# A change to a kernel

A Trainium2 kernel in raw Bass. Each change is traced through the code before it is run; then its result is given, and at the end why.

## The inputs

The reference program's inputs, by name, type and shape:

~~~text
L0_attn_x: float32 [2, 1024, 128]
L0_attn_W_qkv: float32 [384, 128]
L0_attn_b_qkv: float32 [384]
L0_ffn_gate_w: float32 [8, 128]
L0_ffn_experts_gate_up: float32 [8, 352, 128]
L0_ffn_experts_down: float32 [8, 128, 176]
L0_ffn_shared_gate_w: float32 [352, 128]
L0_ffn_shared_up_w: float32 [352, 128]
L0_ffn_shared_down_w: float32 [128, 352]
L0_ffn_shared_expert_gate_w: float32 [1, 128]
L1_attn_wq: float32 [128, 128]
L1_attn_wk: float32 [128, 128]
L1_attn_wv: float32 [128, 128]
L1_attn_wo: float32 [128, 128]
L1_ffn_ln_g: float32 [128]
L1_ffn_ln_b: float32 [128]
L1_ffn_wq: float32 [128, 128]
L1_ffn_wk: float32 [128, 128]
L1_ffn_wv: float32 [128, 128]
L1_ffn_wo: float32 [128, 128]
L1_ffn_gate_w: float32 [8, 128]
L1_ffn_w1: float32 [8, 128, 512]
L1_ffn_b1: float32 [8, 512]
L1_ffn_w2: float32 [8, 512, 128]
L1_ffn_b2: float32 [8, 128]
L2_attn_Wq: float32 [128, 128]
L2_attn_Wk: float32 [128, 128]
L2_attn_Wv: float32 [128, 128]
L2_attn_Wo: float32 [128, 128]
L2_ffn_W_fc: float32 [512, 128]
L2_ffn_ln_w: float32 [512]
L2_ffn_ln_b: float32 [512]
L2_ffn_W_proj: float32 [128, 512]
L3_attn_q_w: float32 [128, 128]
L3_attn_q_b: float32 [128]
L3_attn_k_w: float32 [128, 128]
L3_attn_k_b: float32 [128]
L3_attn_v_w: float32 [128, 128]
L3_attn_v_b: float32 [128]
L3_attn_o_w: float32 [128, 128]
L3_attn_o_b: float32 [128]
L3_attn_ln1_w: float32 [128]
L3_attn_ln1_b: float32 [128]
L3_attn_ln2_w: float32 [128]
L3_attn_ln2_b: float32 [128]
L3_attn_dec_w: float32 [128, 16]
L3_attn_dec_b: float32 [16]
L3_attn_f1_w: float32 [128, 512]
L3_attn_f1_b: float32 [512]
L3_attn_f2_w: float32 [512, 128]
L3_attn_f2_b: float32 [128]
L3_ffn_w1: float32 [512, 128]
L3_ffn_b1: float32 [512]
L3_ffn_w2: float32 [128, 512]
L3_ffn_b2: float32 [128]
~~~

## The kernel

This version passes the check below. Parts that the changes do not touch are left out, as marked.

~~~python
import struct
from collections import namedtuple
from contextlib import ExitStack
import concourse.bass as bass
from concourse import mybir
F32 = mybir.dt.float32
BF16 = mybir.dt.bfloat16
ACT = mybir.ActivationFunctionType
ALU = mybir.AluOpType
AXX = mybir.AxisListType.X
P = 128
D = 128
BATCH, SEQ = 2, 1024
TOKENS = BATCH * SEQ
TILES = TOKENS // P
CHUNK = 512
CHUNKS = TOKENS // CHUNK
TPC = CHUNK // P
# ... lines 19 to 23 left out
PAIRS = WAYS // 2
TAIL = INTER - P
FF = 512
FT = FF // P
TP = 0
# ... lines 29 to 35 left out
    def settle(self, eng, ins):
        self.done(ins)
        eng.wait_ge(self.sem, self.base + self.n)
# ... lines 39 to 41 left out
def macaron(nc, a, out):
    with ExitStack() as ctx:
# ... lines 44 to 47 left out
        def sems(tag, names):
            return Sems(nc, tag, names)
        ps = ctx.enter_context(nc.psum_tensor("ps", [P, 8, 512], F32))[:, :, :]
        x = sb("x", [P, TILES * D])
        xnT = sb("xnT", [P, TOKENS])
        res = sb("res", [P, TILES * D])
        xn = sb("xn", [P, 2, TPC, D])
# ... lines 55 to 58 left out
        shift = sb("shift", [P, CHUNKS, TPC])
        rstd = sb("rstd", [P, CHUNKS, TPC])
        rstd1 = sb("rstd1", [P, CHUNKS, TPC])
# ... lines 62 to 66 left out
        ones = sb("ones", [P, P])
# ... lines 68 to 94 left out
        class Carve:
            def __init__(self):
                self.at = 0
            def __call__(self, n, dt=F32):
                words = n if dt == F32 else n // 2
                view = arena[:, self.at:self.at + words]
                self.at += words
                assert self.at <= ARENA, self.at
                return view if dt == F32 else view.bitcast(dt)
# ... lines 104 to 112 left out
        def col(name, k=0):
            return cols[:, col_at[name] + k:col_at[name] + k + 1]
# ... lines 115 to 118 left out
        def norm_stats(dve, s, t, src, g):
            b = g % CHUNKS
            for n in range(TPC):
                last = nc.vector.bn_stats(stat[:, b, n, :], src(n))
            t.settle(dve, last)
            for n in range(TPC):
                last = nc.vector.bn_aggr(mv[:, b, n, :], stat[:, b, n, :])
            last.then_inc(s.stats, 1)
        def norm_apply(dve, s, src, dst, g):
            b = g % CHUNKS
            dve.wait_ge(s.rstd, g + 1)
            for n in range(TPC):
                last = nc.vector.tensor_scalar(dst(n), src(n), mv[:, b, n, 0:1],
                                               rstd[:, b, n:n + 1], ALU.subtract, ALU.mult)
            return last
        def norm_chunk(dve, s, t, rows_of, ch, g0=0, k0=0):
# ... lines 135 to 153 left out
        def x_rows(ch):
            return lambda n: x[:, ch * CHUNK + n * D:ch * CHUNK + (n + 1) * D]
        def res_rows(ch):
            return lambda n: res[:, ch * CHUNK + n * D:ch * CHUNK + (n + 1) * D]
# ... lines 158 to 160 left out
        def ahead_apply(dve, s, g, after, turned=CHUNKS):
# ... lines 162 to 165 left out
        def norm_gpsimd(pool, s, t, g, double=False):
            if g == 0:
                pool.sem_inc(s.rstd, 1)
                return
            rstd_gpsimd(pool, s, t, g, double)
# ... lines 171 to 184 left out
        def norm_tensor(pe, s, k, bank=TP):
            pe.wait_ge(s.xn, k + 1)
            if k:
                pe.wait_ge(s.xT, k)
            for n in range(TPC):
                last = nc.tensor.transpose(ps[:, bank, n * P:(n + 1) * P], xn[:, k % 2, n, :],
                                           ident[:, :])
            last.then_inc(s.tp, 1)
# ... lines 193 to 195 left out
        RING, FIRST_UP, Y_BANK, GATE = 5, 1, 6, 7
        LAG, HID_RING = 10, 13
        GROUPS = ((0, 1), (1, CHUNKS))
        def moe(tag, after):
# ... lines 200 to 202 left out
            sg = c(3 * CHUNK).rearrange("p (n t) -> p n t", n=3)
# ... lines 204 to 207 left out
            ex = c(TILES * 9).rearrange("p (n e) -> p n e", e=9)
# ... lines 209 to 214 left out
            wd = dram(f"{tag}_w", [CHUNKS, 9, CHUNK])
# ... lines 216 to 237 left out
            def tensor(pe):
                def up(n):
# ... lines 240 to 251 left out
                def down(n):
                    ch, i = divmod(n, ALL_HID)
                    if n == 0:
                        pe.wait_ge(s.shift, 2)
                    if i == 0 and ch:
                        pe.wait_ge(s.ycopy, ch)
                    pe.wait_ge(s.hw, n + 1)
                    nc.tensor.matmul(ps[:, Y_BANK, :], moe_dn[:, i * D:(i + 1) * D],
                                     hid[:, n % HID_RING, :], start=i == 0, stop=i == ALL_HID - 1)\
                        .then_inc(s.dn, 1)
# ... lines 262 to 276 left out
                def turn_logits(g):
                    first, end = GROUPS[g]
                    pe.wait_ge(s.gcopy, end)
                    bank = GATE if g == 0 else Y_BANK
# ... lines 281 to 319 left out
            def scalar(act):
                def copy_turned(ch):
                    act.wait_ge(s.tp, ch + 1)
                    nc.scalar.activation(xnT[:, ch * CHUNK:(ch + 1) * CHUNK], ps[:, TP, :], ACT.Copy)\
                        .then_inc(s.xT, 1)
# ... lines 325 to 375 left out
            def vector(dve):
                t = Tally(s.vec)
                def gating(g):
# ... lines 379 to 381 left out
                    bank = GATE if g == 0 else Y_BANK
# ... lines 383 to 398 left out
                    low = lower.rearrange("p (e f) -> p e f", e=8).unsqueeze(1).to_broadcast([P, m, 8, 8])
# ... lines 400 to 430 left out
                def add(ch):
# ... lines 432 to 460 left out
        def attention(tag, after, hd, full, rope, scale, double):
# ... lines 462 to 695 left out
            def tensor(pe):
                def project(ch, side):
# ... lines 698 to 700 left out
                    banks = proj_banks(ch, side)
# ... lines 702 to 765 left out
                def out_project(ch, n):
# ... lines 767 to 863 left out
                if double:
                    pe.wait_ge(s.x, CHUNKS)
                    xf = xnT.rearrange("p (m t) -> p m t", m=2)
                    def up(e):
                        for f in range(FT):
                            if e:
                                pe.wait_ge(s.gel, 4 * (e - 1) + f + 1)
                            nc.tensor.matmul(ps[:, 2 + f, 0:2 * P], w1[:, e * FF + f * P:e * FF + (f + 1) * P],
                                             xf[:, :, e * P:(e + 1) * P], start=True, stop=True)\
                                .then_inc(s.up, 1)
                    def dn(e):
# ... lines 875 to 892 left out
            def scalar(act):
                act.sem_inc(s.ex, 3)
                act.sem_inc(s.ocp, 1)
                def copy_turned(ch):
                    act.wait_ge(s.tp, ch + 1)
                    t = slice(ch * CHUNK, (ch + 1) * CHUNK)
                    if double:
                        nc.scalar.activation(xnT[:, t], ps[:, TURNED, :], ACT.Identity,
                                             bias=col("ln_b"), scale=col("ln_g")).then_inc(s.xT, 1)
                    else:
                        nc.scalar.activation(xnT[:, t], ps[:, TURNED, :], ACT.Copy).then_inc(s.xT, 1)
# ... lines 904 to 984 left out
                if double:
                    for e in range(EXPERTS):
                        for f in range(FT):
# ... lines 988 to 990 left out
                            nc.scalar.activation(hT2[:, e % 2, f, :], ps[:, 2 + f, 0:2 * P], ACT.Gelu,
                                                 bias=col("b1_l1", FT * e + f)).then_inc(s.gel, 1)
# ... lines 993 to 1064 left out
            def vector(dve):
# ... lines 1066 to 1078 left out
                def rotate(ch, side):
                    tt = slice((ch % 2) * CHUNK, (ch % 2 + 1) * CHUNK)
                    m = ch % 2
                    b0, b1 = proj_banks(ch, side)
# ... lines 1083 to 1168 left out
            return dict(early=table, sync=sync, tensor=tensor, scalar=scalar, gpsimd=gpsimd, vector=vector,
                        sems=s)
        hid2 = sb("hid2", [P, 2 * FT * 2 * P])
        def retention(tag, after):
# ... lines 1173 to 1186 left out
            HEADS = 4 * GROUP
# ... lines 1188 to 1196 left out
            def sync(sp):
                for dst, name in ((tab, "r0_tab"), (blocks, "same"), (one_of, "one_of"),
                                  (place, "place")):
                    sp.dma_start(dst, a[name]).then_inc(s.tab, 16)
# ... lines 1201 to 1292 left out
            def scalar(act):
                def copy_turned(ch):
                    act.wait_ge(s.tp, ch + 1)
                    nc.scalar.activation(xnT[:, ch * CHUNK:(ch + 1) * CHUNK], ps[:, TP, :], ACT.Copy)\
                        .then_inc(s.xT, 1)
# ... lines 1298 to 1309 left out
                def single_heads(w):
# ... lines 1311 to 1314 left out
                    for j in range(GROUP):
                        h = GROUP * g + j
                        last = nc.scalar.activation(qz[:, w % 3, j, :],
                                                    qT[:, ch * CHUNK:(ch + 1) * CHUNK], ACT.Identity,
                                                    bias=one_of[:, HEADS:HEADS + 1],
# ... lines 1320 to 1337 left out
            def vector(dve):
                t = Tally(s.vec)
                norm_chunk(dve, s, t, x_rows, 0)
                for ch in range(CHUNKS):
                    if ch + 1 < CHUNKS:
                        norm_chunk(dve, s, t, x_rows, ch + 1)
                    tt = slice((ch % 2) * CHUNK, (ch % 2 + 1) * CHUNK)
# ... lines 1345 to 1377 left out
                def add(ch):
# ... lines 1379 to 1399 left out
        def ternary_mlp(tag, after):
# ... lines 1401 to 1403 left out
            hT = c(2 * FF).rearrange("p (n f) -> p n f", n=2)
# ... lines 1405 to 1409 left out
            def tensor(pe):
                def up(n):
                    if n >= 2:
                        pe.wait_ge(s.gel, n - 1)
                    nc.tensor.matmul(ps[:, 1 + n % 2, :], xnT[:, n * P:(n + 1) * P], w2fc[:, :],
                                     start=True, stop=True).then_inc(s.up, 1)
                def turn(n):
                    pe.wait_ge(s.hn, n + 1)
                    if n >= 2:
                        pe.wait_ge(s.hT, n - 1)
# ... lines 1420 to 1423 left out
                def down(n):
                    pe.wait_ge(s.hT, n + 1)
                    if n >= 2 * TPC:
                        pe.wait_ge(s.x, n // TPC - 1)
                    for f in range(FT):
                        last = nc.tensor.matmul(ps[:, 5 + n // TPC % 2, n % TPC * P:(n % TPC + 1) * P],
                                                hT[:, n % 2, f * P:(f + 1) * P], w2pj[:, f, :],
                                                start=f == 0, stop=f == FT - 1)
                    last.then_inc(s.y, 1)
                norm_tensor(pe, s, 0)
                norm_tensor(pe, s, 1)
                for n in range(TILES + 3):
                    if n % TPC == 0 and n // TPC + 2 < CHUNKS:
                        norm_tensor(pe, s, n // TPC + 2)
                    if n < TILES:
                        pe.wait_ge(s.xT, n // TPC + 1)
# ... lines 1440 to 1444 left out
            def scalar(act):
                def copy_turned(ch):
                    act.wait_ge(s.tp, ch + 1)
                    nc.scalar.activation(xnT[:, ch * CHUNK:(ch + 1) * CHUNK], ps[:, TP, :], ACT.Copy)\
                        .then_inc(s.xT, 1)
                copy_turned(0)
                copy_turned(1)
                for n in range(TILES + 2):
                    if n % TPC == 0 and n // TPC + 2 < CHUNKS:
                        copy_turned(n // TPC + 2)
                    if n < TILES:
                        act.wait_ge(s.up, n + 1)
                        if n >= 2:
                            act.wait_ge(s.hn, n - 1)
                        nc.scalar.activation(hh[:, n % 2, :], ps[:, 1 + n % 2, :], ACT.Gelu)\
                            .then_inc(s.gel, 1)
                    if n >= 2:
# ... lines 1462 to 1470 left out
                        last.then_inc(s.hT, 1)
# ... lines 1472 to 1484 left out
            def vector(dve):
# ... lines 1486 to 1488 left out
                for n in range(TILES + 1):
                    if n % TPC == 0 and n // TPC + 2 < CHUNKS:
                        norm_chunk(dve, s, t, x_rows, n // TPC + 2)
                    if n < TILES:
                        k = n % 2
                        dve.wait_ge(s.gel, n + 1)
# ... lines 1495 to 1509 left out
            def add(dve, ch):
                dve.wait_ge(s.y, TPC * (ch + 1))
                r = slice(ch * CHUNK, (ch + 1) * CHUNK)
                nc.vector.scalar_tensor_tensor(x[:, r], ps[:, 5 + ch % 2, :], 0.5, x[:, r],
                                               ALU.mult, ALU.add).then_inc(s.x, 1)
            return dict(tensor=tensor, scalar=scalar, gpsimd=gpsimd, vector=vector, sems=s)
        def mlp_tensor(pe, s, w_in, w_out, b_row, hT):
            def up(ch):
                for f in range(FT):
                    if ch:
                        pe.wait_ge(s.gel, 4 * (ch - 1) + f + 1)
                    nc.tensor.matmul(ps[:, 1 + f, :], w_in[:, f * P:(f + 1) * P],
                                     xnT[:, ch * CHUNK:(ch + 1) * CHUNK], start=True, stop=True)\
                        .then_inc(s.up, 1)
            def down(ch):
                pe.wait_ge(s.gel, 4 * ch + 4)
                if ch >= 2:
                    pe.wait_ge(s.x, ch - 1)
                for n in range(TPC):
                    at = ps[:, 5 + ch % 2, n * P:(n + 1) * P]
                    for f in range(FT):
                        nc.tensor.matmul(at, hT[:, ch % 2, f, n * P:(n + 1) * P], w_out[:, f, :],
                                         start=f == 0, stop=False)
                    last = nc.tensor.matmul(at, ones[0:1, :], row(b_row), start=False, stop=True)
                last.then_inc(s.y, 1)
            norm_tensor(pe, s, 0)
            for ch in range(CHUNKS + 1):
                if ch + 1 < CHUNKS:
                    norm_tensor(pe, s, ch + 1)
                if ch < CHUNKS:
                    pe.wait_ge(s.xT, ch + 1)
                    up(ch)
                if ch:
                    down(ch - 1)
        def mlp_gelu(act, s, hT, bias_name, ch):
            for f in range(FT):
                act.wait_ge(s.up, 4 * ch + f + 1)
                if ch >= 2:
# ... lines 1548 to 1554 stand in the diff
            def tensor(pe):
                mlp_tensor(pe, s, w3a, w3b, ROW_L3B2, hT)
            def scalar(act):
                for ch in range(CHUNKS + 1):
                    if ch < CHUNKS:
                        act.wait_ge(s.tp, ch + 1)
                        nc.scalar.activation(xnT[:, ch * CHUNK:(ch + 1) * CHUNK], ps[:, TP, :],
                                             ACT.Copy).then_inc(s.xT, 1)
                    if ch:
                        mlp_gelu(act, s, hT, "l3w_b1", ch - 1)
# ... lines 1565 to 1570 left out
            def vector(dve):
                t = Tally(s.vec)
                norm_chunk(dve, s, t, x_rows, 0)
                norm_chunk(dve, s, t, x_rows, 1)
                for ch in range(CHUNKS):
                    if ch + 2 < CHUNKS:
                        norm_chunk(dve, s, t, x_rows, ch + 2)
                    dve.wait_ge(s.y, ch + 1)
                    r = slice(ch * CHUNK, (ch + 1) * CHUNK)
                    nc.vector.scalar_tensor_tensor(x[:, r], ps[:, 5 + ch % 2, :], 0.5,
                                                   x[:, r], ALU.mult, ALU.add).then_inc(s.x, 1)
                    if ch == 2:
# ... lines 1583 to 1641 stand in the diff
                        pe.wait_ge(s.oT, 1)
                    for h in range(2):
                        nc.tensor.matmul(ps[:, (4 if e < 8 else 6) + h, :], w,
                                         fw[:, n % 3, h * CHUNK:(h + 1) * CHUNK],
                                         start=e in (0, 8), stop=False, skip_group_check=True)
                    pe.wait_ge(s.bq, n + 1)
                    for h in range(2):
                        last = nc.tensor.matmul(ps[:, (4 if e < 8 else 6) + h, :], w,
# ... lines 1650 to 1720 stand in the diff
                        last = nc.scalar.activation(res_rows(ch)(n), x_rows(ch)(n), ACT.Identity,
# ... lines 1722 to 1738 stand in the diff
                    outer_gpsimd(pool, s, t, ch)
                    pool.wait_ge(s.rstd1, ch + 1)
                    t.settle(pool, nc.gpsimd.tensor_tensor(shift[:, ch, :], mv[:, ch, :, 0], rstd1[:, ch, :],
# ... lines 1742 to 1781 stand in the diff
                    if item:
                        v = 8 * b + item - 1
                        src = ps[:, 2 * (v % 2):2 * (v % 2) + 2, :].rearrange("p b t -> p (b t)")
                        dve.wait_ge(s.vps, v + 1)
                        nc.vector.scalar_tensor_tensor(src, src, col("l3_vb", item - 1), phk[:, bb],
                                                       ALU.add, ALU.mult).then_inc(s.kv, 1)
                        dve.wait_ge(s.kv, v + 1)
                    else:
                        src = phk[:, bb]
                    if n >= 3:
                        dve.wait_ge(s.acc, n - 2)
                    nc.vector.tensor_tensor_scan(fw[:, n % 3, :], lam[:, bb], src, 0.0,
                                                 ALU.mult, ALU.add).then_inc(s.fw, 1)
                    nc.vector.tensor_tensor_scan(
                        bw[:, n % 3, 0:SEQ - 1][:, ::-1], src[:, 1:SEQ][:, ::-1],
                        lam[:, b * SEQ + 1:(b + 1) * SEQ][:, ::-1], 0.0, ALU.add, ALU.mult)\
                        .then_inc(s.bw, 1)
                def denominators(b):
                    bb = slice(b * SEQ, (b + 1) * SEQ)
                    dve.wait_ge(s.acc, 9 * b + 1)
                    nc.vector.tensor_scalar(oT[:, bb], ps[:, 6:8, :].rearrange("p b t -> p (b t)"),
# ... lines 1803 to 1846 stand in the diff
        gam = cw(8)
        def boot_sync(sp):
            for dst, name in ((x, "x"), (ident, "ident"), (masks, "masks"), (lower, "lower"),
                              (cols[:, 0:n_cols - 4], "cols"), (rows[0:1, :], "rows"), (raw_fc, "fc2"),
                              (raw_pj, "pj2"), (raw_a, "w13"), (raw_b, "w23")):
                sp.dma_start(dst, a[name]).then_inc(boot.const, 16)
            for dst, name in ((moe_gate, "gate0"), (moe_up, "up0"), (moe_dn, "down0")):
                sp.dma_start(dst, a[name]).then_inc(moe_sem, 16)
        NBOOT = 160
        def boot_gpsimd(pool):
            pool.wait_ge(boot.bw, 1)
# ... lines 1858 to 1875 left out
        def boot_vector(dve):
            t = Tally(boot.vec)
            dve.wait_ge(boot.const, NBOOT)
            nc.vector.memset(neghalf[:, :], -0.5).then_inc(boot.bw, 1)
# ... lines 1880 to 1915 left out
            ahead_apply(dve, boot, 0, "single", 0)
        ROOT8 = 1.0 / 8.0 ** 0.5
        layers = [
            (moe, ("m0",)),
            (retention, ("a0",)),
            (moe, ("m1",)),
            (attention, ("f1", 4, True, None, 0.5, True)),
            (attention, ("a1", 8, False, "r1", ROOT8, False)),
            (attention, ("f2", 4, True, None, 0.5, True)),
# ... lines 1925 to 1931 stand in the diff
        last_sems = sems("final", "out")
        def finish_sync(sp):
            sp.dma_start(out.rearrange("(n p) d -> p n d", p=P),
                         x.rearrange("p (n d) -> p n d", d=D)).then_inc(last_sems.out, 16)
            sp.wait_ge(last_sems.out, 16)
        def run(part, ahead=None):
            loaded = [nc.alloc_semaphore(name=f"{ahead}_loaded")] if ahead in WEIGHTS else []
            def sync(sp):
                if "early" in part:
                    part["early"](sp)
                if loaded:
                    total = load_projections(sp, loaded[0], ahead)
                if "sync" in part:
                    part["sync"](sp)
                if loaded:
                    sp.wait_ge(loaded[0], total)
# ... lines 1948 to 1958 left out
            nc.clear_and_free_semaphores(list(part["sems"]) + loaded)
            nc.all_engine_barrier()
        run(dict(sync=boot_sync, tensor=boot_tensor, scalar=boot_scalar, vector=boot_vector,
                 gpsimd=boot_gpsimd, sems=boot))
        for n, (make, args) in enumerate(layers):
            after = None
            if n + 1 < len(layers):
                double = layers[n + 1][0] is lion or layers[n + 1][1][-1] is True
                after = "outer" if double else "single"
            run(make(args[0], after, *args[1:]), layers[n + 1][1][0] if after else None)
        run(dict(sync=finish_sync, sems=last_sems))
def _layout(i):
# ... lines 1971 to 1984 left out
    dn = np.asarray(i["L0_ffn_experts_down"])
    sg, su, sd = (np.asarray(i["L0_ffn_shared_" + n + "_w"]) for n in ("gate", "up", "down"))
# ... lines 1987 to 1989 left out
    up = np.zeros((UPS_, P, D), f)
    down = np.zeros((P, PAIRS * 3, D), f)
# ... lines 1992 to 2036 left out
    for k, by in (("1", by8), ("2", by8), ("f", by4)):
        o["wq" + k], o["wk" + k] = c(o["wq" + k][:, by]), c(o["wk" + k][:, by])
    o["w1_1"] = c(np.asarray(i["L1_ffn_w1"]).transpose(1, 0, 2)).reshape(D, EXPERTS * FF)
    o["w2_1"] = c(np.asarray(i["L1_ffn_w2"]).reshape(EXPERTS, FT, P, D).transpose(2, 0, 1, 3))\
        .reshape(P, EXPERTS * FT * D)
    o["fc2"] = T(i["L2_ffn_W_fc"])
    o["pj2"] = c(np.asarray(i["L2_ffn_W_proj"]).T.reshape(FT, P, D).transpose(1, 0, 2)).reshape(P, FF)
    o["w13"] = T(i["L3_ffn_w1"])
    o["w23"] = c(np.asarray(i["L3_ffn_w2"]).T.reshape(FT, P, D).transpose(1, 0, 2)).reshape(P, FF)
    o["wd3"] = c(np.asarray(i["L3_attn_dec_w"])[:, feat // hd])
# ... lines 2047 to 2053 stand in the diff
    o["sel"] = c(np.stack([same * (e_of == k)[None, :].astype(f) for k in range(8)], 1))
    b = {"b_q": bqkv[:D], "b_qs": bqkv[:D][half_perm], "b_k": bqkv[D:2 * D],
         "b_ks": bqkv[D:2 * D][half_perm], "ln_g": i["L1_ffn_ln_g"], "ln_b": i["L1_ffn_ln_b"]}
    parts = [np.asarray(b[n]).reshape(P, 1) for n in ("b_q", "b_qs", "b_k", "b_ks", "ln_g", "ln_b")]
    parts.append(np.asarray(i["L1_ffn_b1"]).reshape(EXPERTS * FT, P).T)
    for n in ("L3_ffn_b1", "L2_ffn_ln_w", "L2_ffn_ln_b", "L3_attn_f1_b"):
        parts.append(np.asarray(i[n]).reshape(FT, P).T)
    parts += [np.asarray(i[f"L3_attn_{n}_b"]).reshape(P, 1) for n in "qk"]
    parts.append(np.repeat(np.asarray(i["L3_attn_dec_b"]), 8).reshape(P, 1))
    parts.append(np.repeat(np.asarray(i["L3_attn_v_b"]).reshape(16, 8), 8, 0))
# ... lines 2064 to 2068 left out
UPS_ = 6 * PAIRS
# ... lines 2070 to 2084 left out
~~~

## The check

Each version is built for the chip and then run in the instruction-level simulator with its race detector on. The run must end, and the outputs must be finite and agree with the reference within bounds. A version can fail by a data race, a semaphore race, a deadlock, NaN or inf, wrong values, a read of memory that it has not written, or a refusal by the build. The simulator fills memory that was never written with NaN and refuses most reads of bytes that still belong to an earlier tile.

## Change 1, to the kernel above

~~~diff
--- before.py
+++ after.py
@@ -1548,7 +1548,7 @@
                     act.wait_ge(s.y, ch - 1)
                 nc.scalar.activation(hT[:, ch % 2, f, :], ps[:, 1 + f, :], ACT.Gelu,
                                      bias=col(bias_name, f)).then_inc(s.gel, 1)
-        def binary_mlp(tag, after):
+        def binary_mlp(tag, after, loads=None):
             c = Carve()
             hT = c(2 * FT * CHUNK).rearrange("p (n f t) -> p n f t", n=2, f=FT)
             s = sems(tag, "stats rstd xn tp xT vec pool up gel y x")
@@ -1583,59 +1583,82 @@
                         dve.wait_ge(s.x, 1)
                         ahead_stats(dve, s, t, CHUNKS, after)
                         ahead_apply(dve, s, CHUNKS, after)
-            return dict(tensor=tensor, scalar=scalar, gpsimd=gpsimd, vector=vector, sems=s)
+            part = dict(tensor=tensor, scalar=scalar, gpsimd=gpsimd, vector=vector, sems=s)
+            if loads:
+                part["sync"] = loads
+            return part
+        scan_weights = Carve()
+        scan_weights.at = 2 * FT * CHUNK
+        scan_sem = nc.alloc_semaphore(name="scan_weights")
+        wq3, wk3, wo3, wd3 = (scan_weights(D) for _ in range(4))
+        wv3 = scan_weights(8 * D).rearrange("p (e m) -> p e m", e=8)
+        f13 = scan_weights(FF)
+        f23 = scan_weights(FF).rearrange("p (f d) -> p f d", f=FT)
+        sel3 = scan_weights(8 * P).rearrange("p (e m) -> p e m", e=8)
+        same3 = scan_weights(P)
+        bias3 = scan_weights(2 * D).rearrange("p (k d) -> p k d", k=2)
+        SCAN_LOADS = ((wq3, "wq3"), (wk3, "wk3"), (wd3, "wd3"), (wv3, "wv3"), (same3, "same"), (sel3, "sel"),
+                      (wo3, "wo3"), (bias3, "bias3"), (f13, "f13"), (f23, "f23"))
+        def load_scan_weights(sp):
+            for dst, name in SCAN_LOADS:
+                sp.dma_start(dst, a[name]).then_inc(scan_sem, 16)
         def lion(tag, after):
             c = Carve()
-            wq, wk, wo, wd = (c(D) for _ in range(4))
-            wv = c(8 * D).rearrange("p (e m) -> p e m", e=8)
-            f1 = c(FF)
-            f2 = c(FF).rearrange("p (f d) -> p f d", f=FT)
-            sel = c(8 * P).rearrange("p (e m) -> p e m", e=8)
-            same = c(P)
+            hT = c(2 * FT * CHUNK).rearrange("p (n f t) -> p n f t", n=2, f=FT)
+            c.at = scan_weights.at
             phq = c(TOKENS)
             phk = c(TOKENS)
             lam = c(TOKENS)
-            low = c(2 * CHUNK).rearrange("p (n t) -> p n t", n=2)
+            low = c(2 * CHUNKS * CHUNK).rearrange("p (n k t) -> p n k t", n=CHUNKS, k=2)
             fw = c(3 * SEQ).rearrange("p (n t) -> p n t", n=3)
             bw = c(3 * SEQ).rearrange("p (n t) -> p n t", n=3)
             oT = c(TOKENS)
-            rowo = c(2 * D)
-            hT = c(2 * FT * CHUNK).rearrange("p (n f t) -> p n f t", n=2, f=FT)
-            s = sems(tag, "w stats rstd rstd1 shift resid xn tp xT vec pool pj mn ex vps kv fw bw fq bq acc dn oT y r up gel x")
-            def sync(sp):
-                for dst, name in ((wq, "wq3"), (wk, "wk3"), (wv, "wv3"), (wo, "wo3"), (wd, "wd3"),
-                                  (f1, "f13"), (f2, "f23"), (sel, "sel"), (same, "same")):
-                    sp.dma_start(dst, a[name]).then_inc(s.w, 16)
-                sp.dma_start(rowo[0:1, :], a["rows3"]).then_inc(s.w, 16)
-            NW = 160
+            s = sems(tag, "stats rstd rstd1 shift resid xn tp xT vec pool pj mn rl ex sg vps kv fw bw fq bq acc dn oT "
+                          "y rb r xr up gel x")
+            Q_BANK, K_BANK, D_BANK = (1, 4, 1, 4), (2, 5, 2, 5), (3, 6, 7, 3)
+            OUT_BANK, UP_BANK, DOWN_BANK = (6, 7, 4, 5), (1, 6, 7, 2), (3, 4)
             def tensor(pe):
-                pe.wait_ge(s.w, NW)
-                norm_tensor(pe, s, 0)
-                for ch in range(CHUNKS):
+                def project(ch):
                     pe.wait_ge(s.xT, ch + 1)
                     t = slice(ch * CHUNK, (ch + 1) * CHUNK)
-                    for k, w in enumerate((wq, wk, wd)):
-                        if ch:
-                            pe.wait_ge(s.ex, 3 * (ch - 1) + k + 1)
-                        nc.tensor.matmul(ps[:, 1 + k, :], w, xnT[:, t], start=True, stop=True)\
+                    for k, (w, bank) in enumerate(((wq3, Q_BANK[ch]), (wk3, K_BANK[ch]))):
+                        if ch >= 2:
+                            pe.wait_ge(s.ex, 2 * (ch - 2) + k + 1)
+                            pe.wait_ge(s.mn, 2 * (ch - 2) + k + 1)
+                        nc.tensor.matmul(ps[:, bank, :], w, xnT[:, t], start=True, stop=True)\
                             .then_inc(s.pj, 1)
-                    if ch + 1 < CHUNKS:
-                        norm_tensor(pe, s, ch + 1)
+                    if ch == 3:
+                        pe.wait_ge(s.sg, 1)
+                    nc.tensor.matmul(ps[:, D_BANK[ch], :], wd3, xnT[:, t], start=True, stop=True)\
+                        .then_inc(s.pj, 1)
                 def value(n):
                     b, e = divmod(n, 8)
+                    if n == 0:
+                        pe.wait_ge(s.xT, CHUNKS)
+                        pe.wait_ge(s.ex, 5)
+                        pe.wait_ge(s.rl, 1)
+                    if n == 1:
+                        pe.wait_ge(s.ex, 6)
+                        pe.wait_ge(s.rl, 2)
+                        pe.wait_ge(s.sg, CHUNKS)
                     if n >= 2:
                         pe.wait_ge(s.bw, (n - 2) // 8 * 9 + (n - 2) % 8 + 2)
                     for h in range(2):
                         last = nc.tensor.matmul(ps[:, 2 * (n % 2) + h, :],
-                                                wv[:, e, :],
+                                                wv3[:, e, :],
                                                 xnT[:, b * SEQ + h * CHUNK:b * SEQ + (h + 1) * CHUNK],
                                                 start=True, stop=True)
                     last.then_inc(s.vps, 1)
                 def gather(n):
                     b, item = divmod(n, 9)
                     e = item - 1 if item else 8
-                    w = sel[:, e, :] if e < 8 else same
+                    w = sel3[:, e, :] if e < 8 else same3
                     pe.wait_ge(s.fq, n + 1)
+                    if n == 0:
+                        pe.wait_ge(s.sg, 3)
+                    if n == 1:
+                        pe.wait_ge(s.ex, 8)
+                        pe.wait_ge(s.rl, 4)
                     if b and e == 8:
                         pe.wait_ge(s.dn, 1)
                     if b and e == 0:
@@ -1650,71 +1673,116 @@
                                                 bw[:, n % 3, h * CHUNK:(h + 1) * CHUNK],
                                                 start=False, stop=e in (7, 8), skip_group_check=True)
                     last.then_inc(s.acc, 1)
-                pe.wait_ge(s.ex, 3 * CHUNKS)
+                def out_project(ch):
+                    pe.wait_ge(s.oT, (1, 1, 2, 3)[ch])
+                    if ch < 2:
+                        pe.wait_ge(s.dn, 2)
+                    for n in range(TPC):
+                        t = slice(ch * CHUNK + n * P, ch * CHUNK + (n + 1) * P)
+                        last = nc.tensor.matmul(ps[:, OUT_BANK[ch], n * P:(n + 1) * P], oT[:, t], wo3,
+                                                start=True, stop=True)
+                    last.then_inc(s.y, 1)
+                def up(ch, f):
+                    if ch:
+                        pe.wait_ge(s.gel, 4 * (ch - 1) + f + 1)
+                    elif f in (1, 2):
+                        pe.wait_ge(s.r, f)
+                    elif f == 3:
+                        pe.wait_ge(s.bw, 18)
+                    if f == 0:
+                        pe.wait_ge(s.xT, CHUNKS + ch + 1)
+                    nc.tensor.matmul(ps[:, UP_BANK[f], :], f13[:, f * P:(f + 1) * P],
+                                     xnT[:, ch * CHUNK:(ch + 1) * CHUNK], start=True, stop=True)\
+                        .then_inc(s.up, 1)
+                def down(k):
+                    pe.wait_ge(s.gel, 4 * k + 4)
+                    if k == 1:
+                        pe.wait_ge(s.r, 3)
+                    if k >= 2:
+                        pe.wait_ge(s.x, k - 1)
+                    for n in range(TPC):
+                        at = ps[:, DOWN_BANK[k % 2], n * P:(n + 1) * P]
+                        for f in range(FT):
+                            last = nc.tensor.matmul(at, hT[:, k % 2, f, n * P:(n + 1) * P], f23[:, f, :],
+                                                    start=f == 0, stop=f == FT - 1)
+                    last.then_inc(s.y, 1)
+                norm_tensor(pe, s, 0)
+                pe.wait_ge(scan_sem, 16 * len(SCAN_LOADS))
+                for ch in range(CHUNKS):
+                    project(ch)
+                    if ch + 1 < CHUNKS:
+                        norm_tensor(pe, s, ch + 1)
                 value(0)
                 value(1)
                 nv = 2
-                for n in range(18):
+                for n in range(17):
                     if n % 9 and nv < 16:
                         value(nv)
                         nv += 1
                     gather(n)
-                for ch in range(CHUNKS):
-                    if ch % 2 == 0:
-                        pe.wait_ge(s.oT, ch // 2 + 1)
-                    if ch >= 2:
-                        pe.wait_ge(s.r, ch - 1)
-                    for n in range(TPC):
-                        t = slice(ch * CHUNK + n * P, ch * CHUNK + (n + 1) * P)
-                        at = ps[:, 2 + ch % 2, n * P:(n + 1) * P]
-                        nc.tensor.matmul(at, oT[:, t], wo, start=True, stop=False)
-                        last = nc.tensor.matmul(at, ones[0:1, :], rowo[0:1, 0:D], start=False, stop=True)
-                    last.then_inc(s.y, 1)
+                    if n == 12:
+                        out_project(0)
+                        out_project(1)
+                pe.wait_ge(s.bw, 17)
                 norm_tensor(pe, s, CHUNKS)
-                for ch in range(CHUNKS + 1):
-                    if ch + 1 < CHUNKS:
-                        norm_tensor(pe, s, CHUNKS + ch + 1)
-                    if ch < CHUNKS:
-                        pe.wait_ge(s.xT, CHUNKS + ch + 1)
-                        for f in range(FT):
-                            if ch:
-                                pe.wait_ge(s.gel, 4 * (ch - 1) + f + 1)
-                            nc.tensor.matmul(ps[:, 1 + f, :], f1[:, f * P:(f + 1) * P],
-                                             xnT[:, ch * CHUNK:(ch + 1) * CHUNK], start=True, stop=True)\
-                                .then_inc(s.up, 1)
-                    if ch:
-                        k = ch - 1
-                        pe.wait_ge(s.gel, 4 * k + 4)
-                        if k >= 2:
-                            pe.wait_ge(s.x, k - 1)
-                        for n in range(TPC):
-                            at = ps[:, 5 + k % 2, n * P:(n + 1) * P]
-                            for f in range(FT):
-                                nc.tensor.matmul(at, hT[:, k % 2, f, n * P:(n + 1) * P], f2[:, f, :],
-                                                 start=f == 0, stop=False)
-                            last = nc.tensor.matmul(at, ones[0:1, :], rowo[0:1, D:2 * D], start=False,
-                                                    stop=True)
-                        last.then_inc(s.y, 1)
+                for f in range(3):
+                    up(0, f)
+                norm_tensor(pe, s, CHUNKS + 1)
+                gather(17)
+                up(0, 3)
+                for f in range(3):
+                    up(1, f)
+                out_project(2)
+                out_project(3)
+                up(1, 3)
+                down(0)
+                norm_tensor(pe, s, CHUNKS + 2)
+                down(1)
+                norm_tensor(pe, s, CHUNKS + 3)
+                for ch in range(2, CHUNKS):
+                    for f in range(FT):
+                        up(ch, f)
+                for ch in range(2, CHUNKS):
+                    down(ch)
             def scalar(act):
                 def copy_turned(k, gain, offset):
                     act.wait_ge(s.tp, k + 1)
                     t = slice(k % CHUNKS * CHUNK, (k % CHUNKS + 1) * CHUNK)
                     nc.scalar.activation(xnT[:, t], ps[:, TP, :], ACT.Identity, bias=col(offset),
                                          scale=col(gain)).then_inc(s.xT, 1)
-                copy_turned(0, "l3_g1", "l3_o1")
-                for ch in range(CHUNKS):
+                def exponent(ch, k):
                     t = slice(ch * CHUNK, (ch + 1) * CHUNK)
-                    for k, dst in enumerate((phq, phk, lam)):
-                        if k < 2:
-                            act.wait_ge(s.mn, 2 * ch + k + 1)
-                            nc.scalar.activation(dst[:, t], ps[:, 1 + k, :], ACT.Exp,
-                                                 bias=col(("l3_qb", "l3_kb")[k])).then_inc(s.ex, 1)
-                        else:
-                            act.wait_ge(s.pj, 3 * ch + 3)
-                            nc.scalar.activation(dst[:, t], ps[:, 3, :], ACT.Sigmoid,
-                                                 bias=col("l3_db")).then_inc(s.ex, 1)
-                    if ch + 1 < CHUNKS:
-                        copy_turned(ch + 1, "l3_g1", "l3_o1")
+                    act.wait_ge(s.pj, 3 * ch + k + 1)
+                    nc.scalar.activation((phq, phk)[k][:, t], ps[:, (Q_BANK, K_BANK)[k][ch], :], ACT.Exp,
+                                         bias=col(("l3_qb", "l3_kb")[k])).then_inc(s.ex, 1)
+                def positive(ch, k):
+                    nc.scalar.activation(low[:, ch, k, :], ps[:, (Q_BANK, K_BANK)[k][ch], :], ACT.Relu,
+                                         bias=col(("l3_qb", "l3_kb")[k])).then_inc(s.rl, 1)
+                def decay(ch):
+                    act.wait_ge(s.pj, 3 * ch + 3)
+                    nc.scalar.activation(lam[:, ch * CHUNK:(ch + 1) * CHUNK], ps[:, D_BANK[ch], :],
+                                         ACT.Sigmoid, bias=col("l3_db")).then_inc(s.sg, 1)
+                def gelu(ch, f):
+                    act.wait_ge(s.up, 4 * ch + f + 1)
+                    if ch >= 2:
+                        act.wait_ge(s.y, CHUNKS + ch - 1)
+                    nc.scalar.activation(hT[:, ch % 2, f, :], ps[:, UP_BANK[f], :], ACT.Gelu,
+                                         bias=col("l3_f1b", f)).then_inc(s.gel, 1)
+                for ch in range(2):
+                    copy_turned(ch, "l3_g1", "l3_o1")
+                    exponent(ch, 0)
+                    exponent(ch, 1)
+                copy_turned(2, "l3_g1", "l3_o1")
+                decay(0)
+                decay(1)
+                for ch in range(2, CHUNKS):
+                    for k in range(2):
+                        exponent(ch, k)
+                        positive(ch, k)
+                    if ch == 2:
+                        copy_turned(3, "l3_g1", "l3_o1")
+                decay(2)
+                decay(3)
                 for ch in range(CHUNKS):
                     act.wait_ge(s.shift, ch + 1)
                     for n in range(TPC):
@@ -1722,17 +1790,27 @@
                                                     bias=shift[:, ch, n:n + 1], scale=rstd1[:, ch, n:n + 1])
                     last.then_inc(s.resid, 1)
                 copy_turned(CHUNKS, "l3_g2", "l3_o2")
-                for ch in range(CHUNKS):
-                    if ch + 1 < CHUNKS:
-                        copy_turned(CHUNKS + ch + 1, "l3_g2", "l3_o2")
+                for f in range(3):
+                    gelu(0, f)
+                copy_turned(CHUNKS + 1, "l3_g2", "l3_o2")
+                gelu(0, 3)
+                for f in range(FT):
+                    gelu(1, f)
+                copy_turned(CHUNKS + 2, "l3_g2", "l3_o2")
+                copy_turned(CHUNKS + 3, "l3_g2", "l3_o2")
+                for ch in range(2, CHUNKS):
                     for f in range(FT):
-                        act.wait_ge(s.up, 4 * ch + f + 1)
-                        if ch >= 2:
-                            act.wait_ge(s.y, CHUNKS + ch - 1)
-                        nc.scalar.activation(hT[:, ch % 2, f, :], ps[:, 1 + f, :], ACT.Gelu,
-                                             bias=col("l3_f1b", f)).then_inc(s.gel, 1)
+                        gelu(ch, f)
             def gpsimd(pool):
                 t = Tally(s.pool)
+                def add_bias(to, k, ch):
+                    at = to[:, ch * CHUNK:(ch + 1) * CHUNK].rearrange("p (n d) -> p n d", n=TPC)
+                    return nc.gpsimd.tensor_tensor(at, at, bias3[:, k, :].unsqueeze(1).to_broadcast([P, TPC, D]),
+                                                   ALU.add)
+                def add_residual(ch):
+                    r = slice(ch * CHUNK, (ch + 1) * CHUNK)
+                    pool.wait_ge(s.r, ch + 1)
+                    nc.gpsimd.tensor_tensor(x[:, r], x[:, r], res[:, r], ALU.add).then_inc(s.xr, 1)
                 for ch in range(CHUNKS):
                     norm_gpsimd(pool, s, t, ch, True)
                 for ch in range(CHUNKS):
@@ -1742,40 +1820,68 @@
                                                            ALU.mult))
                     nc.gpsimd.tensor_scalar(shift[:, ch, :], shift[:, ch, :], -1.0, None, ALU.mult)\
                         .then_inc(s.shift, 1)
+                pool.wait_ge(scan_sem, 16 * len(SCAN_LOADS))
                 for n in range(18):
                     bb = slice(n // 9 * SEQ, (n // 9 + 1) * SEQ)
                     pool.wait_ge(s.fw, n + 1)
                     nc.gpsimd.tensor_tensor(fw[:, n % 3, :], fw[:, n % 3, :], phq[:, bb], ALU.mult)\
                         .then_inc(s.fq, 1)
-                    pool.wait_ge(s.bw, n + 1)
-                    nc.gpsimd.tensor_tensor(bw[:, n % 3, :], bw[:, n % 3, :], phq[:, bb], ALU.mult)\
-                        .then_inc(s.bq, 1)
-                for ch in range(CHUNKS):
-                    norm_gpsimd(pool, s, t, CHUNKS + ch)
+                    if n < 17:
+                        pool.wait_ge(s.bw, n + 1)
+                        nc.gpsimd.tensor_tensor(bw[:, n % 3, :], bw[:, n % 3, :], phq[:, bb], ALU.mult)\
+                            .then_inc(s.bq, 1)
+                    if 2 <= n < 2 + CHUNKS:
+                        pool.wait_ge(s.resid, n - 1)
+                        add_bias(res, 0, n - 2).then_inc(s.rb, 1)
+                    if 2 + CHUNKS <= n < 2 + 2 * CHUNKS:
+                        last = add_bias(x, 1, n - 2 - CHUNKS)
+                        if n == 1 + 2 * CHUNKS:
+                            t.settle(pool, last)
+                    if n == 13:
+                        norm_gpsimd(pool, s, t, CHUNKS)
+                        norm_gpsimd(pool, s, t, CHUNKS + 1)
+                    if n in (15, 16):
+                        add_residual(n - 15)
+                norm_gpsimd(pool, s, t, CHUNKS + 2)
+                norm_gpsimd(pool, s, t, CHUNKS + 3)
+                add_residual(2)
+                add_residual(3)
                 if after:
                     rstd_gpsimd(pool, s, t, 2 * CHUNKS, after == "outer")
             def vector(dve):
                 t = Tally(s.vec)
+                def positive(ch, k):
+                    dve.wait_ge(s.pj, 3 * ch + k + 1)
+                    nc.vector.tensor_scalar(low[:, ch, k, :], ps[:, (Q_BANK, K_BANK)[k][ch], :],
+                                            col(("l3_qb", "l3_kb")[k]), 0.0, ALU.add, ALU.max)\
+                        .then_inc(s.mn, 1)
+                def feature(ch, k):
+                    tt = slice(ch * CHUNK, (ch + 1) * CHUNK)
+                    dst = (phq, phk)[k]
+                    dve.wait_ge(s.ex, 2 * ch + k + 1)
+                    if ch >= 2:
+                        dve.wait_ge(s.rl, 2 * (ch - 2) + k + 1)
+                    else:
+                        dve.wait_ge(s.mn, 2 * ch + k + 1)
+                    return nc.vector.scalar_tensor_tensor(dst[:, tt], dst[:, tt], 1.0, low[:, ch, k, :],
+                                                          ALU.min, ALU.add)
+                def decay(ch):
+                    tt = slice(ch * CHUNK, (ch + 1) * CHUNK)
+                    dve.wait_ge(s.sg, ch + 1)
+                    return nc.vector.tensor_scalar(lam[:, tt], lam[:, tt], 1e-8, None, ALU.max)
                 norm_chunk(dve, s, t, x_rows, 0)
                 norm_chunk(dve, s, t, x_rows, 1)
-                for ch in range(CHUNKS):
-                    tt = slice(ch * CHUNK, (ch + 1) * CHUNK)
-                    for k, b in enumerate(("l3_qb", "l3_kb")):
-                        dve.wait_ge(s.pj, 3 * ch + k + 1)
-                        nc.vector.tensor_scalar(low[:, k, :], ps[:, 1 + k, :], col(b), 0.0, ALU.add,
-                                                ALU.max).then_inc(s.mn, 1)
-                    for k, dst in enumerate((phq, phk)):
-                        dve.wait_ge(s.ex, 3 * ch + k + 1)
-                        last = nc.vector.scalar_tensor_tensor(dst[:, tt], dst[:, tt], 1.0,
-                                                              low[:, k, :], ALU.min, ALU.add)
-                    if ch + 2 < CHUNKS:
-                        norm_chunk(dve, s, t, x_rows, ch + 2)
-                    dve.wait_ge(s.ex, 3 * ch + 3)
-                    t.settle(dve, nc.vector.tensor_scalar(lam[:, tt], lam[:, tt], 1e-8, None,
-                                                          ALU.max))
+                for ch in range(2):
+                    positive(ch, 0)
+                    positive(ch, 1)
+                    feature(ch, 0)
+                    feature(ch, 1)
+                    norm_chunk(dve, s, t, x_rows, ch + 2)
                 nc.vector.memset(bw[:, 0, SEQ - 1:SEQ], 0.0)
                 nc.vector.memset(bw[:, 1, SEQ - 1:SEQ], 0.0)
-                t.settle(dve, nc.vector.memset(bw[:, 2, SEQ - 1:SEQ], 0.0))
+                nc.vector.memset(bw[:, 2, SEQ - 1:SEQ], 0.0)
+                decay(0)
+                t.settle(dve, decay(1))
                 def scans(n):
                     b, item = divmod(n, 9)
                     bb = slice(b * SEQ, (b + 1) * SEQ)
@@ -1803,44 +1909,64 @@
                                             1e-6, None, ALU.max).then_inc(s.dn, 1)
                     dve.wait_ge(s.dn, b + 1)
                     t.settle(dve, nc.vector.reciprocal(oT[:, bb], oT[:, bb]))
-                def quotients(b):
-                    bb = slice(b * SEQ, (b + 1) * SEQ)
-                    dve.wait_ge(s.acc, 9 * b + 9)
-                    nc.vector.tensor_tensor(oT[:, bb], oT[:, bb],
-                                            ps[:, 4:6, :].rearrange("p b t -> p (b t)"),
+                def quotients(tt, banks, n):
+                    dve.wait_ge(s.acc, n)
+                    nc.vector.tensor_tensor(oT[:, tt], oT[:, tt], ps[:, banks, :].rearrange("p b t -> p (b t)"),
                                             ALU.mult).then_inc(s.oT, 1)
+                def add_out(ch):
+                    r = slice(ch * CHUNK, (ch + 1) * CHUNK)
+                    dve.wait_ge(s.y, ch + 1)
+                    dve.wait_ge(s.rb, ch + 1)
+                    nc.vector.tensor_tensor(res[:, r], res[:, r], ps[:, OUT_BANK[ch], :], ALU.add)\
+                        .then_inc(s.r, 1)
+                    dve.wait_ge(s.r, ch + 1)
+                    norm_stats(dve, s, t, res_rows(ch), CHUNKS + ch)
+                def second_norm(ch):
+                    k = CHUNKS + ch
+                    dve.wait_ge(s.tp, k - 1)
+                    norm_apply(dve, s, res_rows(ch), lambda n: xn[:, k % 2, n, :], k).then_inc(s.xn, 1)
                 for n in range(18):
                     scans(n)
+                    if n == 0:
+                        feature(2, 0)
+                        feature(2, 1)
+                    if n == 1:
+                        feature(3, 0)
+                        feature(3, 1)
+                    if n == 3:
+                        decay(2)
+                        t.settle(dve, decay(3))
                     if n == 9:
-                        quotients(0)
+                        quotients(slice(0, SEQ), slice(4, 6), 9)
                     if n % 9 == 2:
                         denominators(n // 9)
-                quotients(1)
+                    if n == 13:
+                        add_out(0)
+                        add_out(1)
+                    if n == 14:
+                        second_norm(0)
+                        second_norm(1)
+                dve.wait_ge(s.bw, 18)
+                nc.vector.tensor_tensor(bw[:, 17 % 3, :], bw[:, 17 % 3, :], phq[:, SEQ:2 * SEQ], ALU.mult)\
+                    .then_inc(s.bq, 1)
+                quotients(slice(2 * CHUNK, 3 * CHUNK), slice(4, 5), 18)
+                quotients(slice(3 * CHUNK, 4 * CHUNK), slice(5, 6), 18)
+                add_out(2)
+                add_out(3)
+                second_norm(2)
+                second_norm(3)
                 for ch in range(CHUNKS):
+                    dve.wait_ge(s.y, CHUNKS + ch + 1)
+                    dve.wait_ge(s.xr, ch + 1)
                     r = slice(ch * CHUNK, (ch + 1) * CHUNK)
-                    dve.wait_ge(s.y, ch + 1)
-                    dve.wait_ge(s.resid, ch + 1)
-                    nc.vector.tensor_tensor(res[:, r], res[:, r], ps[:, 2 + ch % 2, :], ALU.add)\
-                        .then_inc(s.r, 1)
-                dve.wait_ge(s.r, CHUNKS)
-                for ch in range(CHUNKS):
-                    r = slice(ch * CHUNK, (ch + 1) * CHUNK)
-                    last = nc.vector.tensor_tensor(x[:, r], x[:, r], res[:, r], ALU.add)
-                t.settle(dve, last)
-                norm_chunk(dve, s, t, res_rows, 0, CHUNKS, CHUNKS)
-                norm_chunk(dve, s, t, res_rows, 1, CHUNKS, CHUNKS)
-                for ch in range(CHUNKS):
-                    if ch + 2 < CHUNKS:
-                        norm_chunk(dve, s, t, res_rows, ch + 2, CHUNKS, CHUNKS)
-                    dve.wait_ge(s.y, CHUNKS + ch + 1)
-                    r = slice(ch * CHUNK, (ch + 1) * CHUNK)
-                    nc.vector.tensor_tensor(x[:, r], x[:, r], ps[:, 5 + ch % 2, :], ALU.add)\
+                    nc.vector.tensor_tensor(x[:, r], x[:, r], ps[:, DOWN_BANK[ch % 2], :], ALU.add)\
                         .then_inc(s.x, 1)
-                    if ch == 2:
+                    if ch == 1:
                         dve.wait_ge(s.x, 1)
                         ahead_stats(dve, s, t, 2 * CHUNKS, after)
+                    if ch == 2:
                         ahead_apply(dve, s, 2 * CHUNKS, after, 2 * CHUNKS)
-            return dict(sync=sync, tensor=tensor, scalar=scalar, gpsimd=gpsimd, vector=vector, sems=s)
+            return dict(tensor=tensor, scalar=scalar, gpsimd=gpsimd, vector=vector, sems=s)
         cw = Carve()
         raw_fc, raw_pj, raw_a, raw_b = (cw(FF) for _ in range(4))
         tmp_v, tmp_s = cw(FF), cw(FF)
@@ -1925,7 +2051,7 @@
             (ternary_mlp, ("t1",)),
             (attention, ("a2", 8, False, "r2", ROOT8, False)),
             (ternary_mlp, ("t2",)),
-            (binary_mlp, ("b1",)),
+            (binary_mlp, ("b1", load_scan_weights)),
             (lion, ("l3",)),
             (binary_mlp, ("b2",)),
         ]
@@ -2047,7 +2173,7 @@
     o["wv3"] = c(np.stack([o["wv3"][:, feat // hd * hd + k] for k in range(hd)], 1))
     o["f13"] = c(np.asarray(i["L3_attn_f1_w"]))
     o["f23"] = c(np.asarray(i["L3_attn_f2_w"]).reshape(FT, P, D).transpose(1, 0, 2))
-    o["rows3"] = np.concatenate([np.asarray(i["L3_attn_o_b"]), np.asarray(i["L3_attn_f2_b"])])[None]
+    o["bias3"] = np.tile(np.stack([np.asarray(i["L3_attn_o_b"]), np.asarray(i["L3_attn_f2_b"])])[None], (P, 1, 1))
     h_of, e_of = feat // hd, feat % hd
     same = (h_of[:, None] == h_of[None, :]).astype(f)
     o["same"] = same
~~~

### Trace

1. Hunks in order.
 - `binary_mlp` takes `loads` and exposes it as `part["sync"]`.
 - `scan_weights` carves wq3 through bias3 from arena word 4096 and adds `scan_sem`.
 - `lion` layout: hT at word 0, `low` widened to 4096 words, new semaphores rl, sg, rb, xr, and bank tables Q, K, D, OUT, UP, DOWN.
 - Tensor: projection over six banks plus bank 7, new waits in `value` and `gather`, interleaved `out_project`, `up`, `down`.
 - Scalar: `exponent`, `positive`, `decay`, `gelu` reordered.
 - GpSimd: `add_bias`, `add_residual`, and `bq` only for n < 17.
 - Vector: features and norms moved among the scans, and the last `bw` product now on this engine with `.then_inc(s.bq, 1)`.
 - Layers and `_layout`: b1 gets the loader, and bias3 replaces rows3.

2. Early loads. Could the DMAs hit live bytes of b1? Its carve holds `hT = c(2 * FT * CHUNK)`, which is words 0 to 4095, and the weights start at `scan_weights.at = 2 * FT * CHUNK` = 4096. The preceding layer is separated by `nc.all_engine_barrier()`. Ten transfers give 160. PE waits `pe.wait_ge(scan_sem, 16 * len(SCAN_LOADS))` before the first use of wq3, and Pool waits the same before bias3. Waiting for the full count satisfies the Trainium skill's DMA page. bias3 is [128,2,128] on both sides. Closed.

3. Space. Old lion: 3712 + 6144 + 1024 + 6144 + 2048 + 256 + 4096 = 23424 words. New: 26496 words, 12 KiB more per partition. `ARENA` is in a left-out line, so the limit cannot be formed.

4. Projection banks. Chunk 0 uses 1, 2, 3; chunk 1 uses 4, 5, 6; chunk 2 uses 1, 2, 7; chunk 3 uses 4, 5, 3. Chunk 2 waits ex 1 and mn 1 for bank 1, then ex 2 and mn 2 for bank 2. Chunk 3 waits ex 3/4, mn 3/4, and sg 1 for bank 3. PE overwrites are covered.
 Do the two readers collide? The old ACT exponent waited `s.mn`; the new one waits only `act.wait_ge(s.pj, 3 * ch + k + 1)`. DVE `positive(0, 0)` waits the same pj 1 and reads the same bank 1. The Trainium skill's PSUM page counts ScalarE read against VectorE read on one bank and quadrant as a collision. So for chunks 0 and 1 this pair is unordered on hardware. Both accesses are reads, so no bytes conflict; whether the check's detector flags it is not shown. Kept as a possible fault.

5. Handover to the value ring. value(0) writes banks 0 and 1: xT 4, ex 5 and rl 1 cover the last readers. value(1) writes 2 and 3: ex 6, rl 2, sg 4. gather(0) writes 6 and 7: sg 3 covers chunk 1's bank 6 and chunk 2's bank 7. gather(1) writes 4 and 5: ex 8, rl 4. Closed.

6. Could the projection deadlock? ACT's `decay(0)` follows copy_turned(2), which needs tp 3, issued after project(1), and project(1) needs no sg. project(3) needs sg 1, which follows. copy_turned(3) needs tp 4, issued after project(2), which waits only chunk 0's ex and mn. The chain advances.

7. Features. phq chunk 1 is ready before the scans. Batch 1's phk and lam are finished at n = 1 and n = 3, with a settle, before scans(9). phq for batch 1 is read by Pool from n = 9 after fw 10, later in DVE order than that settle. Closed.

8. Output. out_project(0) and (1) at n = 12 wait oT 1 and dn 2; banks 6 and 7 were last read by denominators(1), which gives dn 2 after scans(11). add_out(0) at DVE n = 13 waits y 1 and rb 1; Pool gives rb at n = 2 to 5. norm_gpsimd(4) sits in Pool after its n = 13 products, which need fw 14 and bw 14, both issued by DVE before add_out. second_norm at n = 14 then gets rstd. No cycle.

9. Tail banks. norm_tensor(4) writes bank 0 and up(0,0) bank 1 after bw 17; value(14) is consumed at scan 16, whose count is 17. up(0,1) and up(0,2) wait r 1 and r 2 for banks 6 and 7. up(0,3) waits bw 18 for bank 2. out_project(2) waits oT 2 for bank 4, out_project(3) oT 3 for bank 5. down(1) waits r 3. These close.

10. The split `bq`. Pool: `if n < 17:` … `.then_inc(s.bq, 1)`, 17 increments. DVE: after `dve.wait_ge(s.bw, 18)`, one increment on the same semaphore. PE: `pe.wait_ge(s.bq, n + 1)` in gather(n). Is DVE's increment ordered after Pool's sixteenth and seventeenth?
 - `s.bw` is incremented only by DVE, so bw 18 says nothing of Pool.
 - scans(17) waits `dve.wait_ge(s.acc, n - 2)` = acc 15. gather(14) needed bq 15, so 15 Pool increments are certain.
 - scans(17) also waits vps 16. value(15) is issued before gather(15) and waits bw (13 // 8) * 9 + 13 % 8 + 2 = 16, again DVE's count. No Pool ordering follows.
 - The DVE waits before it at n = 14 need only Pool's n = 13 rstd.
 Thus Pool's increments for n = 15 and n = 16 are unordered with DVE's.

11. Follow it. With Pool at 16, DVE's increment makes 17. PE's `wait_ge(s.bq, 17)` in gather(16) passes although Pool has not multiplied bw slot 16 % 3 = 1. The matmul then reads `bw[:, 1, ...]` while Pool writes it in place. Earlier still, with Pool at 15, gather(15)'s wait for 16 can pass the same way.
 Is there a hidden ordering through fq? gather(16) waits fq 17, and Pool issues that fw product before the n = 16 bw product. Fq 17 therefore does not cover the bw product.

12. Likelihood in time. The Trainium skill's GPSIMD page gives two-input fp32 work about half VectorE's rate. Pool does two 1024-element products per n and also `add_residual(0)` between n = 15 and n = 16. DVE after acc 15 has one PSUM product, two scans and the last product. DVE's increment ahead of Pool's seventeenth is quite probable; on any schedule the two remain unordered.

13. Remaining places. `rb`, `xr`, `rl`, `sg`, `mn`, `r`, `oT` each have one incrementing engine. x is written by Pool's add_bias, settled at n = 9, then by add_residual; DVE's final add waits xr. ACT read x for res before `resid`, and add_bias(x) begins at n = 6, after Pool waited resid 4 at n = 5. Closed.

14. Weighing. The certain fault is `s.bq`: increments from two engines with nothing ordering them, and waits for 16 and 17 that either can meet. The shared bank reads of step 4 come earlier but depend on whether read against read is flagged. The forecast is a semaphore race on `bq`, with the data race on `bw` as its consequence.

Verdict before the run: it fails with a semaphore race (chance of passing: 8 in 100).

### Result

The version failed with a data race.

~~~text
PsumBankConflict: PSUM bank conflict (core 0): DVE READ(ps) and the earlier Activation READ(ps) both use PSUM bank 1, partitions 0-31, and nothing orders them: the earlier instruction is Activation instruction #3692 and engine DVE is only synchronized with Activation instructions through #3691.
Prior Instruction I-35956 : ACT Activation wait:S[l3_pj]>=1 out=[dt.float32@arena_set+8064:[[31744, 128], [1, 512]]] in=[dt.float32@ps_set+512:[[4096, 128], [1, 512]], dt.float32@cols_set+54:[[96, 128], [1, 1]], 1, 0] func=ActivationFunctionType.Exp  update:S[l3_ex]++1
Current Instruction I-36240 : DVE TensorScalarPtr wait:S[l3_pj]>=1 out=[dt.float32@arena_set+14208:[[31744, 128], [1, 512]]] in=[dt.float32@ps_set+512:[[4096, 128], [1, 512]], dt.float32@cols_set+54:[[96, 128], [1, 1]], 0] op0=AluOpType.add reverse0=False op1=AluOpType.max reverse1=False apply_transpose=False is_tensor_scalar_addr=False is_scalar_tensor_tensor=False is_tensor_tensor_scan=False negate_second_output=False  update:S[l3_mn]++1
~~~

## Trying a fix

Step 4 found it: ACT `Exp` (#3692, `l3_ex`) and DVE `TensorScalarPtr` (`l3_mn`) both wait only `l3_pj` >= 1 and read bank 1. Chunks 0 and 1 need ACT behind `mn`. Step 10's unordered `bq` increments also need mending: DVE must wait for Pool's 17.

~~~diff
--- before.py
+++ after.py
@@ -1754,4 +1754,6 @@
                     t = slice(ch * CHUNK, (ch + 1) * CHUNK)
                     act.wait_ge(s.pj, 3 * ch + k + 1)
+                    if ch < 2:
+                        act.wait_ge(s.mn, 2 * ch + k + 1)
                     nc.scalar.activation((phq, phk)[k][:, t], ps[:, (Q_BANK, K_BANK)[k][ch], :], ACT.Exp,
                                          bias=col(("l3_qb", "l3_kb")[k])).then_inc(s.ex, 1)
@@ -1948,4 +1950,5 @@
                         second_norm(1)
                 dve.wait_ge(s.bw, 18)
+                dve.wait_ge(s.bq, 17)
                 nc.vector.tensor_tensor(bw[:, 17 % 3, :], bw[:, 17 % 3, :], phq[:, SEQ:2 * SEQ], ALU.mult)\
                     .then_inc(s.bq, 1)
~~~

`mn` 1 to 4 orders each DVE read before its ACT read; DVE issues `positive(ch, 0)` and `positive(ch, 1)` before `feature` waits for `ex`, so no cycle forms. Pool reaches `bq` 17 without the last DVE product, since `r` 1 and `r` 2 come at n = 13; DVE's increment then follows all counted ones. The remaining risk is another hidden fault in the long reordered tail or in left-out lines. Chance of passing: 82 in 100.

The patched version passed the check.

The run confirms that the two waits together pass; the patched version was not run on a chip. The patch cures the reported fault and orders DVE's `bq` increment behind Pool's 17, a hunk that no run tested alone. It gives up the overlap of the two bank reads in chunks 0 and 1, and that of DVE's last product with Pool's last `bw` product. The older `mn` waits in `project` and `feature` are now redundant.

## Why change 1 failed

The deciding rule stands in the message and on the Trainium skill's PSUM page: two engines on one bank and quadrant must be ordered, reads against reads included. Before the change, `act.wait_ge(s.mn, 2 * ch + k + 1)` ahead of the Exp protected these lines.

For `bq`, an increment that a wait did not count is safe only when it is ordered after the wait or after the increments that the wait counted.

A chip can be harmed where the two reads overlap: that page measured ScalarE-read with VectorE-read raising `PSUM_COLLISION` with status 1004 and mostly wrong data when streams overlap. This kernel on a chip: not run.

The trace in hindsight. Step 4 found the exact pair, but ended "whether the check's detector flags it is not shown", and step 14 ranked it second on that ground. The page that step 4 cites already counts reads against reads. The removed `mn` wait before the Exp showed that the order had been there. The pair is unordered on every schedule and is met at the first projection, long before `bq`.

Steps 10 and 11 describe a second fault that stands in the printed code: `bq` was incremented by Pool and DVE with no order. Their counts recompute (acc 15, vps 16, bw 16). No run reported it. The patched version closes it with `dve.wait_ge(s.bq, 17)`, but its pass does not show whether the check would have flagged `bq` without that wait.

Step 6 says that project(2) "waits only chunk 0's ex and mn"; it also waits xT 3, from copy_turned(2), so the conclusion stands.

To carry over. When a change replaces a wait on another reader's semaphore with a wait on the producer's, check whether both engines now read the same PSUM bank and quadrant unordered, and treat read against read as a conflict.
